# Causal attention, context-derived adjacency mixing and a routed expert feed-forward layer

A Trainium2 kernel in raw Bass, and a series of changes to it. Each change is traced through the code, then its result is given.

Attention runs over eight head pairs, and `item_loop` gives each pair eight slots, where slot n scores head n // 4 of the pair for batch n % 4; three slots stand before a seven-pass `Fori` and the last slots stand after it. In a slot `tensor` projects queries, keys or values into `bank_f` (a fill), scores into `bank_s`, transposes probabilities two items back into `bank_t`, and forms value products in `bank_z`, while output projections lag by three items. `scalar` copies high parts and takes exponentials, `vector` takes low parts, masks and row maxima, and `gpsimd` normalises probabilities and splits the weights that `sync` loads. Counting semaphores order the engines: `filled`, `fill_hi` and `fill_lo` number the fills in one sequence, and `ORDER` turns a fill into its place in that sequence. `vector` takes the steps of a top-k adjacency between its attention work; the adjacency mixing, gating and an expert feed-forward loop follow the attention.

## The inputs

The reference program's inputs, by name, type and shape:

~~~text
x: float32 [4, 256, 256]
ctx_512: float32 [4, 256, 64]
L0_attn_W_Q: float32 [16, 128, 256]
L0_attn_W_K: float32 [16, 128, 256]
L0_attn_W_V: float32 [16, 128, 256]
L0_attn_W_O: float32 [16, 256, 128]
L0_xattn_Wq: float32 [64, 64]
L0_xattn_Wk: float32 [64, 64]
L0_xattn_gamma_raw: float32 []
L0_ffn_gate_weight: float32 [32, 256]
L0_ffn_gate_up_proj: float32 [32, 192, 256]
L0_ffn_down_proj: float32 [32, 256, 96]
L0_ffn_similarity: float32 [32, 32]
~~~

## The kernel

This version passes the check below. Parts that the changes do not touch are left out, as marked.

~~~python
from contextlib import ExitStack
import concourse.bass as bass
from concourse import mybir
F32 = mybir.dt.float32
F32R = mybir.dt.float32r
U32 = mybir.dt.uint32
ALU = mybir.AluOpType
ACT = mybir.ActivationFunctionType
AX = mybir.AxisListType
P = 128
BATCH, SEQ, D = 4, 256, 256
TOK = BATCH * SEQ
TILES = TOK // P
KC = D // P
HEADS, DH = 16, 128
PAIRS = HEADS // 2
CTX = 64
TOPK_ADJ = int(SEQ * 0.3)
E, FF = 32, 96
TOP, PRIM = 8, 4
FT = E * FF // P
FG = 3
FSTEPS = FT // FG
BLK = 512
NBLK = TOK // BLK
NEG = -1.0e9
EPS = 1.0e-5
SCALE = float(DH) ** -0.5
ROUNDS = (TOPK_ADJ + 7) // 8
def fills_of_slot(n):
    return {0: [("q", 1)], 1: [("k", 1), ("v", 1)], 2: [("q", 2)], 3: [("k", 2), ("v", 2)],
            4: [("q", 3)], 5: [("v", 3), ("k", 3)], 6: [("q", 0)], 7: [("k", 0), ("v", 0)]}[n]
PER_PAIR = sum(len(fills_of_slot(n)) for n in range(8))
FIRST = [("q", 0), ("k", 0), ("v", 0)]
AT_SLOT = [sum(len(fills_of_slot(m)) for m in range(n)) for n in range(8)]
ORDER = {f: n for n, f in enumerate(FIRST)}
ORDER.update({f: len(FIRST) + AT_SLOT[n] + m
              for n in range(8) for m, f in enumerate(fills_of_slot(n)) if f[1]})
def program(nc, x_tok, x_t, w_qk, w_v, w_o, ctx_t, w_ctx, gamma_raw, gate_t, w_ffn, sim_t, out):
    ctx = ExitStack()
    with ctx:
        def sb(name, shape, dt=F32):
            return ctx.enter_context(nc.sbuf_tensor(name, shape, dt))
        def pair(name, shape):
            return sb(name + "_hi", shape, F32R), sb(name + "_lo", shape, F32R)
        def ps(name, shape):
            return ctx.enter_context(nc.psum_tensor(name, shape, F32))
        def sem(name):
            return ctx.enter_context(nc.semaphore(name))
        ident = sb("ident", [P, P])
        mask = sb("mask", [P, 2 * P])
        iota_e = sb("iota_e", [P, E])
        xs = sb("xs", [P, TILES, D])
        xt_hi, xt_lo = pair("xt", [P, KC, TOK])
        one = sb("one", [P, 1])
        zero = sb("zero", [P, 1])
        adj = sb("adj", [P, TILES * SEQ])
        gam = sb("gam", [P, 4])
        stats = sb("stats", [P, TILES, 6])
        mv = sb("mv", [P, TILES, 2])
        vare, std, rstd = sb("vare", [P, TILES]), sb("std", [P, TILES]), sb("rstd", [P, TILES])
        gate_raw = sb("gate_raw", [P, KC, E])
        gate_hi, gate_lo = pair("gate", [P, KC, E])
        blockdiag = sb("blockdiag", [P, P])
        wf_raw = [sb(f"wf_raw{i}", [P, 6 * P]) for i in range(FG)]
        wf = [pair(f"wf{i}", [P, 6 * P]) for i in range(FG)]
        att = ExitStack()
        def att_sb(name, shape, dt=F32):
            return att.enter_context(nc.sbuf_tensor(name, shape, dt))
        def att_pair(name, shape):
            return att_sb(name + "_hi", shape, F32R), att_sb(name + "_lo", shape, F32R)
        xt_raw = att_sb("xt_raw", [P, KC, TOK])
        raw_a, raw_b = att_sb("raw_a", [P, 2, KC, P]), att_sb("raw_b", [P, 2, KC, P])
        raw_v = att_sb("raw_v", [P, KC, 2 * P])
        raw_o = [att_sb("raw_o0", [P, D]), att_sb("raw_o1", [P, D])]
        wa_hi, wa_lo = att_pair("wa", [P, 2, KC, P])
        wb_hi, wb_lo = att_pair("wb", [P, 2, KC, P])
        wv_hi, wv_lo = att_pair("wv", [P, KC, 2 * P])
        wo = [att_pair("wo0", [P, D]), att_pair("wo1", [P, D])]
        qk = [att_pair("qk0", [P, 2, BLK]), att_pair("qk1", [P, 2, BLK])]
        v_hi, v_lo = att_pair("v", [P, TILES, 2 * DH])
        s_masked_sb = att_sb("s_masked_sb", [P, 3 * P])
        row_max, neg_max = att_sb("row_max", [P, 2]), att_sb("neg_max", [P, 2])
        row_sum, inv_sum = att_sb("row_sum", [P, 2]), att_sb("inv_sum", [P, 2])
        probs, probs_n = att_sb("probs", [P, 3 * P]), [att_sb(f"probs_n{i}", [P, 3 * P]) for i in range(2)]
        pt_hi, pt_lo = att_pair("pt", [P, 3 * P])
        z_hi, z_lo = att_pair("z", [P, 2 * P])
        ctx_sb = att_sb("ctx_sb", [CTX, TOK])
        wctx_sb = att_sb("wctx_sb", [CTX, 2, CTX])
        cq, ck = att_sb("cq", [CTX, TOK]), att_sb("ck", [CTX, TOK])
        sims = att_sb("sims", [P, TILES * SEQ])
        topk_work = [att_sb("topk_work0", [P, SEQ]), att_sb("topk_work1", [P, SEQ])]
        topk_8 = att_sb("topk_8", [P, 8])
        att.close()
        x1 = sb("x1", [P, TILES, D])
        mixed = sb("mixed", [P, TILES, D])
        logits, shifted = sb("logits", [P, TILES, E]), sb("shifted", [P, TILES, E])
        top_v, top_s = sb("top_v", [P, TILES, TOP]), sb("top_s", [P, TILES, TOP])
        top_i, top_if = sb("top_i", [P, TILES, TOP], U32), sb("top_if", [P, TILES, TOP])
        exp_all, exp_top = sb("exp_all", [P, TILES, E]), sb("exp_top", [P, TILES, TOP])
        sum_all, inv_all = sb("sum_all", [P, TILES]), sb("inv_all", [P, TILES])
        sum_top, inv_top = sb("sum_top", [P, TILES]), sb("inv_top", [P, TILES])
        sum_top_c = sb("sum_top_c", [P, TILES])
        prob_top, route_w = sb("prob_top", [P, TILES, TOP]), sb("route_w", [P, TILES, TOP])
        onehot = sb("onehot", [P, TILES, TOP, E])
        onehot_t = sb("onehot_t", [P, TILES, P])
        sec_each = sb("sec_each", [P, TILES, TOP - PRIM, E])
        sec_w = sb("sec_w", [P, TILES, E])
        cand = sb("cand", [P, TILES, PRIM, E])
        best = sb("best", [P, TILES, E])
        moved = [sb(f"moved{i}", [P, TILES, E]) for i in range(PRIM + 1)]
        is_best = sb("is_best", [P, TILES, PRIM, E])
        take = sb("take", [P, TILES, PRIM, E])
        taken, prim_w = sb("taken", [P, TILES, PRIM]), sb("prim_w", [P, TILES, PRIM])
        prim_each = sb("prim_each", [P, TILES, PRIM, E])
        prim_all, kept = sb("prim_all", [P, TILES, E]), sb("kept", [P, TILES, E])
        combine = sb("combine", [P, TILES, E])
        combine_t = sb("combine_t", [E, TOK])
        cw = [sb(f"cw{i}", [P, TOK]) for i in range(FG)]
        silu_g = [sb(f"silu_g{i}", [P, BLK]) for i in range(2)]
        silu_c = [sb(f"silu_c{i}", [P, BLK]) for i in range(2)]
        h_sb = [sb(f"h_sb{i}", [P, BLK]) for i in range(2)]
        h = [pair(f"h{i}", [P, BLK]) for i in range(3)]
        y_sb = sb("y_sb", [P, TILES, D])
        combine_dram = nc.dram_tensor("combine_dram", [E, TOK], F32, kind="Internal").ap()
        acc = [ps(f"acc{b}", [P, 2, D]) for b in range(BATCH)]
        bank_f, bank_s = ps("bank_f", [P, BLK]), ps("bank_s", [P, BLK])
        bank_t, bank_z = ps("bank_t", [P, BLK]), ps("bank_z", [P, BLK])
        sim_banks = [bank_f, bank_s, bank_t, bank_z]
        in_x, in_xt, in_ctx, in_wctx, in_gam = (sem(f"in_{n}") for n in ("x", "xt", "ctx", "wctx", "gam"))
        in_gate, in_sim = sem("in_gate"), sem("in_sim")
        PIECES = "abvop"
        w_in, w_hi_done, w_lo_done = ({k: sem(f"w{k}_{s}") for k in PIECES} for s in ("in", "hi_done", "lo_done"))
        const_made, const_zero = sem("const_made"), sem("const_zero")
        xt_hi_done, xt_lo_done = sem("xt_hi_done"), sem("xt_lo_done")
        ctx_proj, ctx_proj_sb = sem("ctx_proj"), sem("ctx_proj_sb")
        sims_ready, sims_copied, sig_done, adj_scaled = (sem(n) for n in ("sims_ready", "sims_copied", "sig_done", "adj_scaled"))
        gam_sig, gam_done = sem("gam_sig"), sem("gam_done")
        seeded = sem("seeded")
        passed_pool, passed_dve = sem("passed_pool"), sem("passed_dve")
        filled, fill_hi, fill_lo = sem("filled"), sem("fill_hi"), sem("fill_lo")
        scored, masked, neg_done, exp_done = (sem(n) for n in ("scored", "masked", "neg_done", "exp_done"))
        inv_done, norm_done, turned = sem("inv_done"), sem("norm_done"), sem("turned")
        pt_hi_done, pt_lo_done, pv_done = sem("pt_hi_done"), sem("pt_lo_done"), sem("pv_done")
        z_hi_done, z_lo_done, projected = sem("z_hi_done"), sem("z_lo_done"), sem("projected")
        topk_step = sem("topk_step")
        ln_step, std_done, eps_done = sem("ln_step"), sem("std_done"), sem("eps_done")
        adj_sum, x1_done, mixed_done, x2_done = (sem(n) for n in ("adj_sum", "x1_done", "mixed_done", "x2_done"))
        x2_turned, x2t_hi_done, x2t_lo_done = sem("x2_turned"), sem("x2t_hi_done"), sem("x2t_lo_done")
        gate_hi_done, gate_lo_done, logits_done = sem("gate_hi_done"), sem("gate_lo_done"), sem("logits_done")
        route, exps_done, onehot_turned, onehot_sb, cand_done = (sem(n) for n in ("route", "exps_done", "onehot_turned", "onehot_sb", "cand_done"))
        bd_made = sem("bd_made")
        seeded2, combine_turned, combine_sb, combine_out = (sem(n) for n in ("seeded2", "combine_turned", "combine_sb", "combine_out"))
        wf_in, wf_hi_done, wf_lo_done, cw_in = ([sem(f"{n}{i}") for i in range(FG)] for n in ("wf_in", "wf_hi", "wf_lo", "cw_in"))
        gu_done, silu_done, silu_c_done, h_done, h_hi_done, h_lo_done, down_done = (
            sem(n) for n in ("gu_done", "silu_done", "silu_c_done", "h_done", "h_hi_done", "h_lo_done", "down_done"))
        y_done, y_out = sem("y_done"), [sem(f"y_out{b}") for b in range(BATCH)]
        def wait(eng, semaphore, value):
            if not isinstance(value, int) or value > 0:
                eng.wait_ge(semaphore, value)
        def settle(eng):
            eng.sem_inc(passed_pool if eng is nc.gpsimd else passed_dve, 1)
        raw_of = {"a": raw_a[:].rearrange("p s c e -> p (s c e)"), "b": raw_b[:].rearrange("p s c e -> p (s c e)"),
                  "v": raw_v[:].rearrange("p c e -> p (c e)"), "o": raw_o[0][:], "p": raw_o[1][:]}
        hi_of = {"a": wa_hi[:].rearrange("p s c e -> p (s c e)"), "b": wb_hi[:].rearrange("p s c e -> p (s c e)"),
                 "v": wv_hi[:].rearrange("p c e -> p (c e)"), "o": wo[0][0][:], "p": wo[1][0][:]}
        lo_of = {"a": wa_lo[:].rearrange("p s c e -> p (s c e)"), "b": wb_lo[:].rearrange("p s c e -> p (s c e)"),
                 "v": wv_lo[:].rearrange("p c e -> p (c e)"), "o": wo[0][1][:], "p": wo[1][1][:]}
        def piece_dram(k, q):
            if k == "v":
                return w_v[bass.ds(q, 1)].rearrange("o p n -> p (o n)")
            src, head = (w_qk if k in "ab" else w_o), 2 * q + (k in "bp")
            return src[bass.ds(head, 1)].rearrange("o p n -> p (o n)")
        SPLIT_SLOT = {3: ("a", 1), 5: ("v", 1), 4: ("p", 0), 7: ("b", 1), 0: ("o", 0)}
        LAG_PV, LAG_OUT = 2, 3
        def item_loop(eng, slot):
            for k in range(LAG_OUT):
                slot(k, k, 0, lambda lag, k=k: k >= lag, True)
            with eng.Fori(0, PAIRS - 1) as q:
                for k in range(LAG_OUT, LAG_OUT + 8):
                    slot(q * 8 + k, k % 8, q + k // 8, lambda lag: True, True)
            for k in range(LAG_OUT, LAG_OUT + 8):
                slot(8 * (PAIRS - 1) + k, k % 8, PAIRS - 1, lambda lag, k=k: k - lag < 8, False)
        def fills_in(n, q, live, more):
            fills = [f for f in fills_of_slot(n) if live(0) and (more or f[1])]
            return fills, PER_PAIR * q + len(FIRST) + AT_SLOT[n]
        def fill_views(what, f):
            if what == "v":
                return v_hi[:, 2 * f:2 * f + 2, :], v_lo[:, 2 * f:2 * f + 2, :]
            hi, lo = qk[f % 2]
            s = "qk".index(what)
            return hi[:, s, :], lo[:, s, :]
        def fill_src(what):
            return bank_f[:] if what != "v" else bank_f[:].rearrange("p (t e) -> p t e", t=2)
        def turn_bank(t):
            return [bank_s, bank_t, bank_z, bank_f][t // 2][:, (t % 2) * 2 * P:(t % 2 + 1) * 2 * P].rearrange("p (c n) -> p c n", c=KC)
        def turned_batch(b):
            return [bank_s, bank_t, bank_z, bank_f][b][:].rearrange("p (t c n) -> p t c n", t=2, c=KC)
        def of_batch(xt, b):
            return xt[:, :, b * SEQ:(b + 1) * SEQ].rearrange("p c (t n) -> p t c n", t=2)
        G, U = [bank_f, bank_t], [bank_s, bank_z]
        def split_at_slot(k, s, K, last, split):
            if k == 4 and not last:
                split(0, s + 1)
            elif k == 0 and not isinstance(K, int):
                split(1, s)
            elif k == 2:
                split(2, s)
        def ffn_loop(eng, slot):
            slot(0, 0, 0, False)
            slot(1, 1, 0, False)
            with eng.Fori(0, FSTEPS - 1) as s:
                for k in range(2, 2 * FG + 2):
                    slot(s * 2 * FG + k, k % (2 * FG), s + k // (2 * FG), False)
            for k in range(2, 2 * FG + 2):
                slot(2 * FG * (FSTEPS - 1) + k, k % (2 * FG), FSTEPS - 1, True)
        block = ctx.enter_context(nc.Block())
        @block.sync
        def _(sp):
            def load_piece(k, q):
                wait(sp, w_lo_done[k], q)
                sp.dma_start(raw_of[k], piece_dram(k, q)).then_inc(w_in[k], 16)
            sp.dma_start(ctx_sb[:], ctx_t).then_inc(in_ctx, 16)
            sp.dma_start(wctx_sb[:], w_ctx).then_inc(in_wctx, 16)
            sp.dma_start(gam[:, 0:1], gamma_raw.to_broadcast([P, 1])).then_inc(in_gam, 16)
            sp.dma_start(xt_raw[:], x_t).then_inc(in_xt, 16)
            load_piece("a", 0)
            load_piece("v", 0)
            sp.dma_start(xs[:], x_tok.rearrange("(t p) d -> p t d", p=P)).then_inc(in_x, 16)
            for k in "bop":
                load_piece(k, 0)
            sp.dma_start(gate_raw[:], gate_t).then_inc(in_gate, 16)
            sp.wait_ge(const_zero, 2)
            for i in range(PRIM):
                sp.dma_start(blockdiag[i * E:(i + 1) * E, i * E:(i + 1) * E], sim_t).then_inc(in_sim, 16)
            for i in range(FG):
                sp.dma_start(wf_raw[i][:], w_ffn[i]).then_inc(wf_in[i], 16)
            with sp.Fori(1, PAIRS) as q:
                for k in "avbop":
                    load_piece(k, q)
            sp.wait_ge(combine_sb, 1)
            sp.dma_start(combine_dram, combine_t[:]).then_inc(combine_out, 16)
            sp.wait_ge(combine_out, 16)
            def load_cw(i, row_of):
                at = 0
                while at < P:
                    expert, inside = divmod(i * P + at, FF)
                    n = min(FF - inside, P - at)
                    src = combine_dram[bass.ds(row_of(expert), 1), :].to_broadcast([n, TOK])
                    sp.dma_start(cw[i][at:at + n, :], src).then_inc(cw_in[i], 16)
                    at += n
            for i in range(FG):
                load_cw(i, lambda expert: expert)
            with sp.Fori(1, FSTEPS) as s:
                for i in range(FG):
                    sp.wait_ge(wf_lo_done[i], s)
                    sp.dma_start(wf_raw[i][:], w_ffn[bass.ds(s * FG + i, 1)].rearrange("o p n -> p (o n)"))\
                        .then_inc(wf_in[i], 16)
                    sp.wait_ge(silu_c_done, s * 2 * FG - 2 * FG + 2 * i + 2)
                    load_cw(i, lambda expert: s * 4 + expert)
            for b in range(BATCH):
                sp.wait_ge(y_done, 2 * b + 2)
                sp.dma_start(out[b * SEQ:(b + 1) * SEQ].rearrange("(t p) d -> p t d", p=P),
                             y_sb[:, 2 * b:2 * b + 2, :]).then_inc(y_out[b], 16)
            for b in range(BATCH):
                sp.wait_ge(y_out[b], 16)
        @block.gpsimd
        def _(pool):
            pool.memset(ident[:], 0.0).then_inc(const_zero, 1)
            pool.memset(blockdiag[:], 0.0).then_inc(const_zero, 1)
            pool.memset(mask[:], 0.0).then_inc(const_zero, 1)
            pool.memset(one[:], 1.0).then_inc(const_zero, 1)
            pool.memset(zero[:], 0.0).then_inc(const_zero, 1)
            pool.wait_ge(const_zero, 5)
            pool.affine_select(out=ident[:], in_=ident[:], compare_op=ALU.not_equal, fill=1.0, base=0,
                               pattern=[[-1, P]], channel_multiplier=1).then_inc(const_made, 1)
            pool.affine_select(out=mask[:, P:], in_=mask[:, P:], compare_op=ALU.is_ge, fill=NEG, base=0,
                               pattern=[[-1, P]], channel_multiplier=1).then_inc(const_made, 1)
            pool.iota(iota_e[:], pattern=[[1, E]], base=0, channel_multiplier=0,
                      allow_small_or_imprecise_dtypes=True).then_inc(const_made, 1)
            def round_to_hi(dst, src):
                return pool.tensor_scalar(dst, src, one[0:src.shape[0], 0:1], zero[0:src.shape[0], 0:1], ALU.mult, ALU.add)
            def split_hi(k, q, free=None):
                pool.wait_ge(w_in[k], (q + 1) * 16)
                if free is not None:
                    pool.wait_ge(*free)
                settle(pool)
                round_to_hi(hi_of[k], raw_of[k]).then_inc(w_hi_done[k], 1)
# ... lines 289 to 300 left out
            round_to_hi(gate_hi[:].rearrange("p c e -> p (c e)"), gate_raw[:].rearrange("p c e -> p (c e)")).then_inc(gate_hi_done, 1)
            def slot(N, n, q, live, more):
                if live(0):
                    dst = probs_n[n % 2]
                    pool.wait_ge(inv_done, N + 1)
                    wait(pool, turned, N - 1)
                    settle(pool)
                    pool.tensor_scalar(dst[:, 0:P], probs[:, 0:P], inv_sum[:, 0:1], zero[:, 0:1],
                                       ALU.mult, ALU.add).then_inc(norm_done, 1)
                    pool.tensor_scalar(dst[:, P:], probs[:, P:], inv_sum[:, 1:2], zero[:, 0:1],
                                       ALU.mult, ALU.add).then_inc(norm_done, 1)
                k, ahead = SPLIT_SLOT.get(n, (None, 0))
                if k and live(0) and (more or not ahead) and not (isinstance(N, int) and N == 0):
                    free = {"a": (filled, PER_PAIR * q + ORDER["k", 1] + 1),
                            "v": (filled, PER_PAIR * q + ORDER["v", 3] + 1),
                            "b": (filled, PER_PAIR * q + ORDER["k", 3] + 1),
                            "o": (projected, q * 8 - 4), "p": (projected, q * 8 + 1)}[k]
                    split_hi(k, q + ahead, free)
                    pool.wait_ge(w_hi_done[k], q + ahead + 1)
                    pool.tensor_tensor(lo_of[k], raw_of[k], hi_of[k].bitcast(F32), ALU.subtract).then_inc(w_lo_done[k], 1)
            item_loop(pool, slot)
            def split_ffn(i, s):
                pool.wait_ge(wf_in[i], (s + 1) * 16)
                settle(pool)
                round_to_hi(wf[i][0][:], wf_raw[i][:]).then_inc(wf_hi_done[i], 1)
            for i in range(FG - 1):
                split_ffn(i, 0)
            def ffn_slot(K, k, s, last):
                if last and k < 2:
                    return
                i, c = k // 2, k % 2
                pool.wait_ge(cw_in[i], s * 32 + 32)
                pool.wait_ge(silu_done, K + 1)
                wait(pool, h_done, K - 1)
                pool.tensor_tensor(silu_c[k % 2][:], silu_g[k % 2][:], cw[i][:, c * BLK:(c + 1) * BLK],
                                   ALU.mult).then_inc(silu_c_done, 1)
                split_at_slot(k, s, K, last, split_ffn)
            ffn_loop(pool, ffn_slot)
        @block.scalar
        def _(act):
            for n, dst in enumerate((cq, cq, ck, ck)):
                if n % 2 == 0:
                    act.wait_ge(ctx_proj, n + 1)
# ... lines 344 to 353 left out
            def fill_copy(what, f, index):
                act.wait_ge(filled, index + 1)
                act.activation(fill_views(what, f)[0], fill_src(what), ACT.Copy).then_inc(fill_hi, 1)
            for index, (what, f) in enumerate(FIRST):
                fill_copy(what, f, index)
            def slot(N, n, q, live, more):
                fills, base = fills_in(n, q, live, more)
                if live(LAG_OUT):
                    act.wait_ge(pv_done, N - LAG_OUT + 1)
                    act.activation(z_hi[:], bank_z[:, 0:2 * P], ACT.Copy).then_inc(z_hi_done, 1)
                if live(LAG_PV):
                    act.wait_ge(turned, N - LAG_PV + 1)
                    act.activation(pt_hi[:], bank_t[:, 0:3 * P], ACT.Copy).then_inc(pt_hi_done, 1)
                if fills:
                    fill_copy(*fills[0], base)
                if live(0):
                    act.wait_ge(neg_done, N + 1)
                    wait(act, norm_done, N * 2)
                    for j, (lo, hi) in enumerate(((0, P), (P, 3 * P))):
                        act.activation(probs[:, lo:hi], s_masked_sb[:, lo:hi], ACT.Exp, bias=neg_max[:, j:j + 1],
                                       scale=SCALE, accum_out=row_sum[:, j:j + 1]).then_inc(exp_done, 1)
                if len(fills) > 1:
                    fill_copy(*fills[1], base + 1)
            item_loop(act, slot)
            act.wait_ge(eps_done, 1)
# ... lines 379 to 387 left out
            def ffn_slot(K, k, s, last):
                if not (last and k < 2):
                    act.wait_ge(gu_done, K + 1)
                    wait(act, silu_c_done, K - 1)
                    act.activation(silu_g[k % 2][:], G[k % 2][:], ACT.Silu).then_inc(silu_done, 1)
                if not isinstance(K, int) or K >= 1:
                    if last and k == 1:
                        return
                    act.wait_ge(h_done, K)
                    act.activation(h[(k - 1) % 3][0][:], h_sb[(k - 1) % 2][:], ACT.Copy).then_inc(h_hi_done, 1)
# ... lines 398 to 401 left out
        def _(dve):
            for n, dst in enumerate((cq, cq, ck, ck)):
                if n % 2 == 1:
                    dve.wait_ge(ctx_proj, n + 1)
# ... lines 406 to 412 left out
            def minus_hi(dst, src, hi):
                return dve.tensor_tensor(dst, src, hi.bitcast(F32), ALU.subtract)
            def split_lo(k, q):
                dve.wait_ge(w_hi_done[k], q + 1)
                minus_hi(lo_of[k], raw_of[k], hi_of[k]).then_inc(w_lo_done[k], 1)
# ... lines 418 to 422 left out
            def fill_rest(what, f, index):
                dve.wait_ge(fill_hi, index + 1)
                hi, lo = fill_views(what, f)
                minus_hi(lo, fill_src(what), hi).then_inc(fill_lo, 1)
            for index, (what, f) in enumerate(FIRST):
                fill_rest(what, f, index)
            split_lo("b", 0)
# ... lines 430 to 433 left out
            STEPS = 2 * ROUNDS + 1
            def topk(t, j):
                base = t * STEPS if not isinstance(t, int) else t * STEPS
                if j:
                    dve.wait_ge(topk_step, base + j)
# ... lines 439 to 453 left out
            TOPK_OF = {3: (0, 3), 4: (3, 6), 5: (6, 9), 6: (9, 12), 7: (12, 15), 0: (15, 17), 1: (17, 19), 2: (19, STEPS)}
            def slot(N, n, q, live, more):
                fills, base = fills_in(n, q, live, more)
                first, end = TOPK_OF[n]
                steps = [(q if n >= LAG_OUT or not more else q - 1, j) for j in range(first, end)] if live(LAG_OUT) else []
                def one_step():
                    if steps:
                        topk(*steps.pop(0))
                if live(LAG_OUT):
                    dve.wait_ge(z_hi_done, N - LAG_OUT + 1)
                    minus_hi(z_lo[:], bank_z[:, 0:2 * P], z_hi[:]).then_inc(z_lo_done, 1)
                one_step()
                if live(LAG_PV):
                    dve.wait_ge(pt_hi_done, N - LAG_PV + 1)
                    minus_hi(pt_lo[:], bank_t[:, 0:3 * P], pt_hi[:]).then_inc(pt_lo_done, 1)
                one_step()
                if len(fills) > 1:
                    fill_rest(*fills[0], base)
                if live(0):
                    dve.wait_ge(scored, N + 1)
                    wait(dve, exp_done, N * 2)
                    settle(dve)
                    dve.tensor_tensor_reduce(out=s_masked_sb[:, 0:P], in0=bank_s[:, 0:P], in1=mask[:, P:], scale=1.0,
                                             scalar=-3.0e38, op0=ALU.add, op1=ALU.max, accum_out=row_max[:, 0:1]).then_inc(masked, 1)
                    dve.tensor_tensor_reduce(out=s_masked_sb[:, P:], in0=bank_s[:, P:3 * P], in1=mask[:], scale=1.0,
                                             scalar=-3.0e38, op0=ALU.add, op1=ALU.max, accum_out=row_max[:, 1:2]).then_inc(masked, 1)
                    dve.wait_ge(masked, N * 2 + 2)
                    dve.tensor_scalar(neg_max[:], row_max[:], -SCALE, None, ALU.mult).then_inc(neg_done, 1)
                one_step()
                if fills:
                    fill_rest(*fills[-1], base + len(fills) - 1)
                if live(0):
                    dve.wait_ge(exp_done, N * 2 + 2)
                    wait(dve, norm_done, N * 2)
                    dve.reciprocal(inv_sum[:], row_sum[:]).then_inc(inv_done, 1)
                while steps:
                    one_step()
            item_loop(dve, slot)
            count = [0]
            def link(ins):
                count[0] += 1
                ins.then_inc(ln_step, 1)
                dve.wait_ge(ln_step, count[0])
            def moments(src):
                for t in range(TILES):
                    ins = dve.bn_stats(stats[:, t, :], src(t))
                link(ins)
                for t in range(TILES):
                    ins = dve.bn_aggr(mv[:, t, :], stats[:, t, :])
                link(ins)
                dve.tensor_scalar(vare[:], mv[:, :, 1], EPS, None, ALU.add).then_inc(eps_done, 1)
            def inverse(n):
                dve.wait_ge(std_done, n)
                link(dve.reciprocal(rstd[:], std[:]))
# ... lines 508 to 547 left out
            def col(a, n):
                return a[:].rearrange("p (t o) -> p t o", o=1).to_broadcast([P, TILES, n])
            link(dve.tensor_tensor(prob_top[:], exp_top[:], col(inv_all, TOP), ALU.mult))
            link(dve.tensor_reduce(sum_top[:], prob_top[:], AX.X, ALU.add))
# ... lines 552 to 588 left out
            def split_ffn(i, s):
                dve.wait_ge(wf_hi_done[i], s + 1)
                minus_hi(wf[i][1][:], wf_raw[i][:], wf[i][0][:]).then_inc(wf_lo_done[i], 1)
            for i in range(FG - 1):
                split_ffn(i, 0)
            def ffn_slot(K, k, s, last):
                if not (last and k < 2):
                    dve.wait_ge(silu_c_done, K + 1)
                    wait(dve, h_lo_done, K - 1)
                    dve.tensor_tensor(h_sb[k % 2][:], U[k % 2][:], silu_c[k % 2][:], ALU.mult).then_inc(h_done, 1)
                if (not isinstance(K, int) or K >= 1) and not (last and k == 1):
                    dve.wait_ge(h_hi_done, K)
                    minus_hi(h[(k - 1) % 3][1][:], h_sb[(k - 1) % 2][:], h[(k - 1) % 3][0][:]).then_inc(h_lo_done, 1)
                split_at_slot(k, s, K, last, split_ffn)
# ... lines 603 to 610 left out
        def _(pe):
            def three(dst, a, b, start, stop, first_of=True):
                (ah, al), (bh, bl) = a, b
                pe.matmul(dst, ah, bh, start=start, stop=False, skip_group_check=True)
                pe.matmul(dst, ah, bl, start=False, stop=False, skip_group_check=True)
                return pe.matmul(dst, al, bh, start=False, stop=stop, skip_group_check=True)
            pe.wait_ge(in_ctx, 16)
            pe.wait_ge(in_wctx, 16)
# ... lines 619 to 628 left out
            def seed(t):
                return pe.matmul(acc[t // 2][:, t % 2, :], ident[:], xs[:, t, :], start=(t % 2 == 0), stop=(t % 2 == 1),
                                 skip_group_check=True)
            for t in range(TILES):
                ins = seed(t)
            ins.then_inc(seeded, 1)
            def fill(what, f, index):
                wait(pe, fill_lo, index)
                g = f // 2
                if what == "v":
                    for j in range(2):
                        t = 2 * f + j
                        for c in range(KC):
                            tok = slice(t * P, (t + 1) * P)
                            ins = three(bank_f[:, j * 2 * P:(j + 1) * 2 * P], (xt_hi[:, c, tok], xt_lo[:, c, tok]),
                                        (wv_hi[:, c, :], wv_lo[:, c, :]), j == 0 and c == 0, j == 1 and c == KC - 1)
                else:
                    hi, lo = (wa_hi, wa_lo) if g == 0 else (wb_hi, wb_lo)
# ... lines 647 to 654 left out
            pe.wait_ge(w_lo_done["v"], 1)
            for index, (what, f) in enumerate(FIRST):
                fill(what, f, index)
            def need_weights(what, f, q):
                if (what, f) == ("q", 0):
                    pe.wait_ge(w_lo_done["a"], q + 2)
                elif (what, f) == ("v", 0):
                    pe.wait_ge(w_lo_done["v"], q + 2)
                elif (what, f) == ("q", 2):
                    pe.wait_ge(w_lo_done["b"], q + 1)
            def slot(N, n, q, live, more):
                fills, base = fills_in(n, q, live, more)
                if live(LAG_PV):
                    pe.wait_ge(norm_done, (N - LAG_PV) * 2 + 2)
                    wait(pe, pt_lo_done, N - LAG_PV)
                    for j in range(3):
                        ins = pe.transpose(bank_t[:, j * P:(j + 1) * P], probs_n[n % 2][:, j * P:(j + 1) * P], ident[:])
                    ins.then_inc(turned, 1)
                if len(fills) > 1:
                    need_weights(*fills[0], q)
                    fill(*fills[0], base)
                if live(0):
                    g = n // 2
                    pe.wait_ge(fill_lo, PER_PAIR * q + ORDER["k", g] + 1)
                    wait(pe, masked, N * 2)
                    (hi, lo), off = qk[g % 2], (n % 2) * SEQ
                    for j in range(2):
                        tok, keys = slice(off + j * P, off + (j + 1) * P), slice(off, off + (j + 1) * P)
                        ins = three(bank_s[:, (0, P)[j]:(P, 3 * P)[j]], (hi[:, 0, tok], lo[:, 0, tok]),
                                    (hi[:, 1, keys], lo[:, 1, keys]), j == 0, j == 1)
                    ins.then_inc(scored, 1)
                if len(fills) == 1:
                    need_weights(*fills[0], q)
                    fill(*fills[0], base)
                if live(LAG_OUT):
                    m = (n - LAG_OUT) % 8
                    a, b = m // 4, m % 4
                    pe.wait_ge(z_lo_done, N - LAG_OUT + 1)
                    if b == 0:
                        pe.wait_ge(w_lo_done["op"[a]], q + 1)
                    for j in range(2):
                        part = slice(j * P, (j + 1) * P)
                        ins = three(acc[b][:, j, :], (z_hi[:, part], z_lo[:, part]), (wo[a][0][:], wo[a][1][:]), False, False)
                    ins.then_inc(projected, 1)
                if len(fills) > 1:
                    need_weights(*fills[1], q)
                    fill(*fills[1], base + 1)
                if live(LAG_PV):
                    m = (n - LAG_PV) % 8
                    a, b = m // 4, m % 4
                    pe.wait_ge(pt_lo_done, N - LAG_PV + 1)
                    if a == 0:
                        pe.wait_ge(fill_lo, PER_PAIR * q + ORDER["v", b] + 1)
                    wait(pe, z_lo_done, N - LAG_PV)
                    e = slice(a * DH, (a + 1) * DH)
                    three(bank_z[:, 0:2 * P], (v_hi[:, 2 * b, e], v_lo[:, 2 * b, e]), (pt_hi[:, 0:2 * P], pt_lo[:, 0:2 * P]), True, False)
                    three(bank_z[:, P:2 * P], (v_hi[:, 2 * b + 1, e], v_lo[:, 2 * b + 1, e]),
                          (pt_hi[:, 2 * P:], pt_lo[:, 2 * P:]), False, True).then_inc(pv_done, 1)
            item_loop(pe, slot)
            pe.wait_ge(topk_step, TILES * (2 * ROUNDS + 1))
            for t in range(TILES):
                b, r = t // 2, t % 2
                dst = sim_banks[b]
                for c in range(2):
                    part = dst[:, r * SEQ + c * P:r * SEQ + (c + 1) * P]
                    blk = adj[:, (2 * b + c) * SEQ + r * P:(2 * b + c) * SEQ + (r + 1) * P]
                    pe.matmul(part, blk, ident[:], start=(r == 0 and c == 0), stop=False, skip_group_check=True)
                ins = pe.matmul(dst[:, r * SEQ:(r + 1) * SEQ], ident[:], adj[:, t * SEQ:(t + 1) * SEQ], start=False,
                                stop=True, skip_group_check=True)
# ... lines 724 to 735 left out
            for t in range(TILES):
                tok = slice(t * P, (t + 1) * P)
                for c in range(KC):
                    ins = three(bank_f[:, t * E:(t + 1) * E], (xt_hi[:, c, tok], xt_lo[:, c, tok]), (gate_hi[:, c, :], gate_lo[:, c, :]),
                                t == 0 and c == 0, t == TILES - 1 and c == KC - 1)
            ins.then_inc(logits_done, 1)
            pe.wait_ge(route, 4)
# ... lines 743 to 756 left out
            def ffn_slot(K, k, s, last):
                i, c = k // 2, k % 2
                if not (last and k < 2):
                    if c == 0:
                        pe.wait_ge(wf_lo_done[i], s + 1)
                    wait(pe, h_done, K - 1)
                    hi, lo = wf[i]
                    part = slice(c * BLK, (c + 1) * BLK)
                    for g, bank in enumerate((G[k % 2], U[k % 2])):
                        for d in range(KC):
                            w = slice((g * KC + d) * P, (g * KC + d + 1) * P)
                            ins = three(bank[:], (hi[:, w], lo[:, w]), (xt_hi[:, d, part], xt_lo[:, d, part]), d == 0, d == KC - 1)
                    ins.then_inc(gu_done, 1)
                if not isinstance(K, int) or K >= 2:
                    j = ((k - 2) % (2 * FG)) // 2
                    hi, lo = wf[j]
# ... lines 773 to 779 left out
_OUT = [((BATCH, SEQ, D), "float32")]
def kernel(x, ctx_512, L0_attn_W_Q, L0_attn_W_K, L0_attn_W_V, L0_attn_W_O, L0_xattn_Wq, L0_xattn_Wk,
# ... lines 782 to 785 left out
    def heads_t(w):
        return np.asarray(w).reshape(HEADS, DH, KC, P).transpose(0, 3, 2, 1)
    tokens = np.asarray(x).reshape(TOK, D)
    w_qk = np.stack([heads_t(L0_attn_W_Q), heads_t(L0_attn_W_K)], axis=2).reshape(HEADS, P, -1)
# ... lines 790 to 808 left out
    args = {k: nc.dram_tensor(k, v.shape, mybir.dt.from_np(v.dtype), kind="ExternalInput").ap() for k, v in arrays.items()}
    out = nc.dram_tensor("out", [TOK, D], F32, kind="ExternalOutput").ap()
    program(nc, **args, out=out)
    r = run(nc, [arrays], core_ids=[0])
    return r.results[0]["out"].reshape(BATCH, SEQ, D)
~~~

## The check

Each version is built for the chip and then run in the instruction-level simulator with its race detector on. The run must end, and the outputs must be finite and agree with the reference within bounds. A version can fail by a data race (a PSUM bank conflict among them), a semaphore race, a deadlock, NaN or inf, wrong values, a read of memory that it has not written, or a refusal by the build. The simulator fills memory that was never written with NaN and refuses most reads of bytes that still belong to an earlier tile.

## Change 1, to the kernel above

~~~diff
--- before.py
+++ after.py
@@ -28,10 +28,10 @@
 SCALE = float(DH) ** -0.5
 ROUNDS = (TOPK_ADJ + 7) // 8
 def fills_of_slot(n):
-    return {0: [("q", 1)], 1: [("k", 1), ("v", 1)], 2: [("q", 2)], 3: [("k", 2), ("v", 2)],
-            4: [("q", 3)], 5: [("v", 3), ("k", 3)], 6: [("q", 0)], 7: [("k", 0), ("v", 0)]}[n]
+    return {0: [("v", 1)], 1: [("k", 1), ("v", 2)], 2: [("q", 2)], 3: [("k", 2), ("v", 3)],
+            4: [("q", 3)], 5: [("k", 3), ("q", 0)], 6: [("k", 0)], 7: [("v", 0), ("q", 1)]}[n]
 PER_PAIR = sum(len(fills_of_slot(n)) for n in range(8))
-FIRST = [("q", 0), ("k", 0), ("v", 0)]
+FIRST = [("q", 0), ("k", 0), ("v", 0), ("q", 1)]
 AT_SLOT = [sum(len(fills_of_slot(m)) for m in range(n)) for n in range(8)]
 ORDER = {f: n for n, f in enumerate(FIRST)}
 ORDER.update({f: len(FIRST) + AT_SLOT[n] + m
@@ -171,7 +171,7 @@
                 return w_v[bass.ds(q, 1)].rearrange("o p n -> p (o n)")
             src, head = (w_qk if k in "ab" else w_o), 2 * q + (k in "bp")
             return src[bass.ds(head, 1)].rearrange("o p n -> p (o n)")
-        SPLIT_SLOT = {3: ("a", 1), 5: ("v", 1), 4: ("p", 0), 7: ("b", 1), 0: ("o", 0)}
+        SPLIT_SLOT = {3: ("a", 1), 4: ("p", 0), 5: ("v", 1), 6: ("b", 1), 0: ("o", 0)}
         LAG_PV, LAG_OUT = 2, 3
         def item_loop(eng, slot):
             for k in range(LAG_OUT):
@@ -182,7 +182,7 @@
             for k in range(LAG_OUT, LAG_OUT + 8):
                 slot(8 * (PAIRS - 1) + k, k % 8, PAIRS - 1, lambda lag, k=k: k - lag < 8, False)
         def fills_in(n, q, live, more):
-            fills = [f for f in fills_of_slot(n) if live(0) and (more or f[1])]
+            fills = [f for f in fills_of_slot(n) if live(0) and (more or f not in FIRST)]
             return fills, PER_PAIR * q + len(FIRST) + AT_SLOT[n]
         def fill_views(what, f):
             if what == "v":
~~~

The change reorders `fills_of_slot`, adds `("q", 1)` to `FIRST`, makes `fills_in` filter by `FIRST`, and moves the "b" split to slot 6. Two things are to be checked: whether every `ORDER` entry read by a wait on `fill_lo` or `filled` gives that fill's true place in the sequence, and whether the slot 7 refill of `qk[1]` lands only after that slot's scores have read it.

`PER_PAIR` is 12 and `len(FIRST)` is 4, so slot n's fills start at 12q + 4 + `AT_SLOT[n]`, with `AT_SLOT` equal to [0, 1, 3, 4, 6, 7, 9, 10]. Writing `("k", 1)` as k1, pair 0 issues v1 at 4, k1 5, v2 6, q2 7, k2 8, v3 9, q3 10, k3 11, then q0 12, k0 13, v0 14, q1 15. The last four are the `FIRST` positions 0 to 3 plus 12. The printed waits look up "k" and "v" entries, and all eight match. `if f[1]` sets q1 to 15 instead of 3, but those waits do not read it.

In slot 7, v0 is `fills[0]` and q1 is `fills[1]`. `tensor` issues the slot's scores from `qk[1]` between the two. `fill_copy` writes the high part after `filled` counts q1, and `fill_rest` writes the low part after `fill_hi`. The Trainium skill's TensorE page states that matmuls complete in program order, so the scores have read `qk[1]` first. The same holds in slot 5, where q0 refills `qk[0]` as `fills[1]`, after that slot's scores.

Verdict: it passes the check.

Result: the version passed the check.

## Change 2, on top of change 1

~~~diff
--- before.py
+++ after.py
@@ -35,7 +35,7 @@
 AT_SLOT = [sum(len(fills_of_slot(m)) for m in range(n)) for n in range(8)]
 ORDER = {f: n for n, f in enumerate(FIRST)}
 ORDER.update({f: len(FIRST) + AT_SLOT[n] + m
-              for n in range(8) for m, f in enumerate(fills_of_slot(n)) if f[1]})
+              for n in range(8) for m, f in enumerate(fills_of_slot(n)) if f not in FIRST})
 def program(nc, x_tok, x_t, w_qk, w_v, w_o, ctx_t, w_ctx, gamma_raw, gate_t, w_ffn, sim_t, out):
     ctx = ExitStack()
     with ctx:
@@ -171,7 +171,7 @@
                 return w_v[bass.ds(q, 1)].rearrange("o p n -> p (o n)")
             src, head = (w_qk if k in "ab" else w_o), 2 * q + (k in "bp")
             return src[bass.ds(head, 1)].rearrange("o p n -> p (o n)")
-        SPLIT_SLOT = {3: ("a", 1), 4: ("p", 0), 5: ("v", 1), 6: ("b", 1), 0: ("o", 0)}
+        SPLIT_SLOT = {3: ("a", 1), 5: ("v", 1), 4: ("p", 0), 7: ("b", 1), 0: ("o", 0)}
         LAG_PV, LAG_OUT = 2, 3
         def item_loop(eng, slot):
             for k in range(LAG_OUT):
~~~

The change makes `ORDER.update` skip the members of `FIRST` instead of fills with index 0, and puts the "b" split of `SPLIT_SLOT` in slot 7. Two things are to be checked: whether the next pair's `wb_hi` and `wb_lo` are ready before the `("q", 2)` fill reads them, and whether each `ORDER` entry used in a wait matches the order in which the fills are issued.

`split_lo("b", 0)` gives `w_lo_done["b"]` its first count, and each slot 7 split on `gpsimd` adds one. Pair q's slot 7 therefore brings it to q + 2. The `("q", 2)` fill stands in slot 2 of the next pair, where `need_weights` waits for that pair's number plus one, again q + 2. The low part is subtracted after a wait on `w_hi_done`, so this count covers both buffers.

The slot 7 split itself waits for `filled` at 12q + 12, reached by the `("k", 3)` fill of slot 5, and for `w_in["b"]` at (q + 2) × 16. The largest such count is 128, in pair 6, and `sync` issues eight loads of 16. Neither wait needs the later slot 2.

With `len(FIRST)` 4, the fills after `FIRST` go out as v1 4, k1 5, v2 6, q2 7, k2 8, v3 9, q3 10, k3 11. `ORDER` holds those numbers, and keeps q0 0, k0 1, v0 2, q1 3 from `FIRST`; their refills go out 12 later. Every wait that uses `ORDER` names its fill.

Verdict: it passes the check.

Result: the version passed the check.

## Change 3, to the kernel above

~~~diff
--- before.py
+++ after.py
@@ -28,8 +28,8 @@
 SCALE = float(DH) ** -0.5
 ROUNDS = (TOPK_ADJ + 7) // 8
 def fills_of_slot(n):
-    return {0: [("q", 1)], 1: [("k", 1), ("v", 1)], 2: [("q", 2)], 3: [("k", 2), ("v", 2)],
-            4: [("q", 3)], 5: [("v", 3), ("k", 3)], 6: [("q", 0)], 7: [("k", 0), ("v", 0)]}[n]
+    return {0: [("q", 1), ("v", 1)], 1: [("k", 1), ("v", 2)], 2: [("q", 2), ("v", 3)], 3: [("k", 2)],
+            4: [("q", 3)], 5: [("k", 3)], 6: [("q", 0)], 7: [("k", 0), ("v", 0)]}[n]
 PER_PAIR = sum(len(fills_of_slot(n)) for n in range(8))
 FIRST = [("q", 0), ("k", 0), ("v", 0)]
 AT_SLOT = [sum(len(fills_of_slot(m)) for m in range(n)) for n in range(8)]
~~~

The change moves the `("v", 1)`, `("v", 2)` and `("v", 3)` fills to second place in slots 0, 1 and 2, leaving slots 3 and 5 one fill each. Two things are to be checked: whether each refill of `v_hi` and `v_lo` follows the previous pair's last lagged read of that batch, and whether the engines' fill order in one- and two-fill slots lets every `fill_lo` wait be met.

On `tensor` the value product of item N − 2 ends slot N. Batch b of the second head is thus read in slots 6 and 7 and in the next pair's slots 0 and 1. The refills are `fills[1]`: v0 in slot 7, v1 in slot 0, v2 in slot 1, v3 in slot 2, each one slot after that batch's last read. The Trainium skill's TensorE page states that matmuls complete in program order. `fill_copy` waits on `filled` and `fill_rest` on `fill_hi`, so both writes follow the read.

Fills go out as q1 3, v1 4, k1 5, v2 6, q2 7, v3 8, k2 9, q3 10, k3 11. With two fills, all three engines take the first before the scores' work and the second after it; q1 and q2 thus go out before the scores of slots 0 and 2, which read the other buffer of `qk`. With one, `tensor` fills after scoring, `scalar` copies before its `neg_done` wait, and `vector` subtracts after raising `neg_done`. Scores wait for `fill_lo` 12q + 2, 6, 10, 12 from slots 0, 2, 4, 6; products wait for 12q + 3, 5, 7, 9 in slots 2 to 5. Each count belongs to a fill of an earlier slot, and a fill's own wait asks only for the fills before it, so every wait is met.

Verdict: it passes the check.

Result: the version passed the check.

## Change 4, on top of change 1

This one passes the check and is taken as given; a later change starts from it.

~~~diff
--- before.py
+++ after.py
@@ -35,7 +35,7 @@
 AT_SLOT = [sum(len(fills_of_slot(m)) for m in range(n)) for n in range(8)]
 ORDER = {f: n for n, f in enumerate(FIRST)}
 ORDER.update({f: len(FIRST) + AT_SLOT[n] + m
-              for n in range(8) for m, f in enumerate(fills_of_slot(n)) if f[1]})
+              for n in range(8) for m, f in enumerate(fills_of_slot(n)) if f not in FIRST})
 def program(nc, x_tok, x_t, w_qk, w_v, w_o, ctx_t, w_ctx, gamma_raw, gate_t, w_ffn, sim_t, out):
     ctx = ExitStack()
     with ctx:
~~~

## Change 5, on top of change 4

~~~diff
--- before.py
+++ after.py
@@ -171,7 +171,7 @@
                 return w_v[bass.ds(q, 1)].rearrange("o p n -> p (o n)")
             src, head = (w_qk if k in "ab" else w_o), 2 * q + (k in "bp")
             return src[bass.ds(head, 1)].rearrange("o p n -> p (o n)")
-        SPLIT_SLOT = {3: ("a", 1), 4: ("p", 0), 5: ("v", 1), 6: ("b", 1), 0: ("o", 0)}
+        SPLIT_SLOT = {2: ("a", 1), 4: ("v", 1), 3: ("p", 0), 6: ("b", 1), 0: ("o", 0)}
         LAG_PV, LAG_OUT = 2, 3
         def item_loop(eng, slot):
             for k in range(LAG_OUT):
~~~

The change moves three splits in `SPLIT_SLOT` one slot earlier: "a" to slot 2, "p" to slot 3 and "v" to slot 4. Two things are to be checked: whether `wv_hi` is overwritten only after the `("v", 3)` fill has read it, and whether every `w_in["a"]` count awaited in slot 2, in each pair that `item_loop` runs, is reached by the loads on the sync queue.

The four value fills of a pair stand at 2, 4, 6 and 9, and `("v", 3)`, at 9, is the second fill of slot 3. In slot 4 `gpsimd` waits for `filled` at 12q + 10 before it rounds into `wv_hi`. That count includes the last reader, so this order holds.

`item_loop` runs slots 0 to 2 of pair 7 inside its `Fori`, at q = 6 and k = 8 to 10, with `more` True. In slot 2, item 58, the "a" split passes `(more or not ahead)` and becomes a split for pair 8. `split_hi` then asks `w_in["a"]` for (8 + 1) × 16 = 144. `sync` issues `load_piece("a", 0)` and seven more in `sp.Fori(1, PAIRS)`, so the count ends at 8 × 16 = 128.

`gpsimd` stops there, having normalised items 0 to 58, which leaves `norm_done` at 118. `scalar` at item 60 needs 120 before its exponentials. `vector` at item 60 waits for both of them on `exp_done`, and `tensor` at item 61 needs `norm_done` 120 to transpose item 59. No engine can proceed.

Verdict: it deadlocks.

Result: the version deadlocked.

~~~text
DeadlockException: Deadlock detected!
simulate(): machine quiescent with 12 timeline(s) still parked — deadlock:
  The program has branches, so an instruction said to be still to come may never run.
  Core 0: PL is stuck at I-3140 (FusedRegOps, just before kernel.py:282): wa_in (Sem107) is 128 and must be >= 144. Everything found on this core that adds to it has run; SP I-83 (DMACopy, kernel.py:222) is the last in program order.
  Core 0: ACT is stuck at I-768 (Activation, kernel.py:373): norm_done (Sem145) is 118 and must be >= 120. PL I-283 (TensorScalarPtr, kernel.py:308) adds 1 on each pass of its loop, and PL is stuck in that loop at I-3140; 25 more instructions would add to it.
[cut]
~~~

## Change 6, to the kernel above

~~~diff
--- before.py
+++ after.py
@@ -171,7 +171,7 @@
                 return w_v[bass.ds(q, 1)].rearrange("o p n -> p (o n)")
             src, head = (w_qk if k in "ab" else w_o), 2 * q + (k in "bp")
             return src[bass.ds(head, 1)].rearrange("o p n -> p (o n)")
-        SPLIT_SLOT = {3: ("a", 1), 5: ("v", 1), 4: ("p", 0), 7: ("b", 1), 0: ("o", 0)}
+        SPLIT_SLOT = {2: ("a", 1), 4: ("v", 1), 3: ("p", 0), 6: ("b", 1), 0: ("o", 0)}
         LAG_PV, LAG_OUT = 2, 3
         def item_loop(eng, slot):
             for k in range(LAG_OUT):
~~~

The change moves four splits in `SPLIT_SLOT` one slot earlier: "a" to slot 2, "p" to 3, "v" to 4 and "b" to 6. Two things are to be checked: whether `item_loop` runs the slot 2 split only for pairs whose "a" weights are loaded and counted in `w_in`, and whether the slot 4 wait on `filled` for `("v", 3)` can be met while `gpsimd` is held there.

Inside the `Fori`, k = 10 calls slot 2 for pair q + 1 with `more` True, so the pass q = 6 runs slot 2 of pair 7 as item 58. There `("a", 1)` passes `(more or not ahead)`, and `split_hi` gets piece 8. Its line `pool.wait_ge(w_in[k], (q + 1) * 16)` asks for 144. `sync` loads "a" once before its loop and once in each of the seven passes of `sp.Fori(1, PAIRS)`, giving 128. There is no weight for a pair 8, so this wait is never met.

`("v", 3)` stands at 10, the first fill of slot 5, and the slot 4 split waits for `filled` 12q + 11. `gpsimd` has by then normalised slot 4's item. To issue that fill `tensor` needs nothing of `gpsimd` later than slot 3's normalised item; its other waits there, such as the one for the `("q", 3)` remainder, are on `vector`, so this wait can be met.

At item 58 `norm_done` stays at 59 × 2 = 118. `scalar` needs 120 at item 60, `vector` waits there for that item's `exp_done`, and `tensor` needs 120 at item 61. All stand behind `gpsimd`.

Verdict: it deadlocks.

Result: the version deadlocked.

~~~text
DeadlockException: Deadlock detected!
simulate(): machine quiescent with 12 timeline(s) still parked — deadlock:
  The program has branches, so an instruction said to be still to come may never run.
  Core 0: PL is stuck at I-3136 (FusedRegOps, just before kernel.py:282): wa_in (Sem107) is 128 and must be >= 144. Everything found on this core that adds to it has run; SP I-83 (DMACopy, kernel.py:222) is the last in program order.
  Core 0: ACT is stuck at I-766 (Activation, kernel.py:373): norm_done (Sem145) is 118 and must be >= 120. PL I-283 (TensorScalarPtr, kernel.py:308) adds 1 on each pass of its loop, and PL is stuck in that loop at I-3136; 25 more instructions would add to it.
[cut]
~~~

## Change 7, to the kernel above

This one passes the check and is taken as given; later changes start from it.

~~~diff
--- before.py
+++ after.py
@@ -182,7 +182,7 @@
             for k in range(LAG_OUT, LAG_OUT + 8):
                 slot(8 * (PAIRS - 1) + k, k % 8, PAIRS - 1, lambda lag, k=k: k - lag < 8, False)
         def fills_in(n, q, live, more):
-            fills = [f for f in fills_of_slot(n) if live(0) and (more or f[1])]
+            fills = [f for f in fills_of_slot(n) if live(0) and (more or f not in FIRST)]
             return fills, PER_PAIR * q + len(FIRST) + AT_SLOT[n]
         def fill_views(what, f):
             if what == "v":
~~~

## Change 8, on top of change 7

~~~diff
--- before.py
+++ after.py
@@ -35,7 +35,7 @@
 AT_SLOT = [sum(len(fills_of_slot(m)) for m in range(n)) for n in range(8)]
 ORDER = {f: n for n, f in enumerate(FIRST)}
 ORDER.update({f: len(FIRST) + AT_SLOT[n] + m
-              for n in range(8) for m, f in enumerate(fills_of_slot(n)) if f[1]})
+              for n in range(8) for m, f in enumerate(fills_of_slot(n)) if f not in FIRST})
 def program(nc, x_tok, x_t, w_qk, w_v, w_o, ctx_t, w_ctx, gamma_raw, gate_t, w_ffn, sim_t, out):
     ctx = ExitStack()
     with ctx:
@@ -171,7 +171,7 @@
                 return w_v[bass.ds(q, 1)].rearrange("o p n -> p (o n)")
             src, head = (w_qk if k in "ab" else w_o), 2 * q + (k in "bp")
             return src[bass.ds(head, 1)].rearrange("o p n -> p (o n)")
-        SPLIT_SLOT = {3: ("a", 1), 5: ("v", 1), 4: ("p", 0), 7: ("b", 1), 0: ("o", 0)}
+        SPLIT_SLOT = {3: ("a", 1), 4: ("p", 0), 5: ("v", 1), 6: ("b", 1), 0: ("o", 0)}
         LAG_PV, LAG_OUT = 2, 3
         def item_loop(eng, slot):
             for k in range(LAG_OUT):
~~~

The change makes `ORDER.update` skip the members of `FIRST` and moves the "b" split of `SPLIT_SLOT` from slot 7 to slot 6. Two things are to be checked: whether the last fill reading `wb_hi` and `wb_lo` has ended before the slot 6 split overwrites them, and whether `ORDER` still gives each fill the position at which it is issued.

The "q" and "k" fills with f // 2 equal to 1 read `wb_hi` and `wb_lo`: q2 at 6, k2 at 7, q3 at 9 and k3 at 11. The last, `("k", 3)`, is `fills[1]` of slot 5. In slot 6 `split_hi` waits for `filled` at 12q + 12 before rounding, and the low part is written after `w_hi_done`. The Trainium skill's TensorE page states that matmuls complete in program order, so all four fills have read the old weights.

The next reader is q2 in the following pair's slot 2. It waits for `w_lo_done["b"]` at its pair number plus one: one from `split_lo("b", 0)` and one per earlier slot 6. Pair 6 asks `w_in["b"]` for 128, which eight loads give; pair 7 has `more` False in slot 6 and skips the split.

`FIRST` holds `("q", 0)`, `("k", 0)` and `("v", 0)`, the only fills with index 0. `ORDER` thus has q1 3, k1 4, v1 5, q2 6, k2 7, v2 8, q3 9, v3 10, k3 11, which equals 3 + `AT_SLOT[n]` + m for each.

Verdict: it passes the check.

Result: the version passed the check.
